# A change to a kernel

A Trainium2 kernel in Tile for eight cores. Each change is traced through the code before it is run; then its result is given, and at the end why.

## The inputs

From the reference program:

~~~python
kernel_name = 'mk_sandwich_d1_jaxref_r4_19a851'
~~~

The reference program's inputs, by name, type and shape, before any split over the cores:

~~~text
L0_attn_x: bfloat16 [4, 1024, 512]
L0_attn_time_decay: bfloat16 [512]
L0_attn_time_first: bfloat16 [512]
L0_attn_time_mix_k: bfloat16 [1, 1, 512]
L0_attn_time_mix_v: bfloat16 [1, 1, 512]
L0_attn_time_mix_r: bfloat16 [1, 1, 512]
L0_attn_Wk: bfloat16 [512, 512]
L0_attn_Wv: bfloat16 [512, 512]
L0_attn_Wr: bfloat16 [512, 512]
L0_attn_Wo: bfloat16 [512, 512]
L0_ffn_gate_w: bfloat16 [64, 512]
L0_ffn_e_bias: bfloat16 [64]
L0_ffn_w1: bfloat16 [64, 256, 512]
L0_ffn_w2: bfloat16 [64, 512, 256]
L0_ffn_shared_up_w: bfloat16 [1024, 512]
L0_ffn_shared_down_w: bfloat16 [512, 1024]
~~~

## The kernel

This version passes the check below. Parts that the changes do not touch are left out, as marked.

~~~python
from contextlib import ExitStack
import numpy as np
from concourse import bass, mybir
from concourse.kernels.custom_comms.operand import get_peer_info
from concourse.libnrt import PhysicalAddress, logical_to_physical_core_id
# ... lines 6 to 11 stand in the diff
    f = "L0_ffn_"
    return {
        p + "time_decay": ("hbm",),
        p + "time_first": ("hbm",),
# ... lines 16 to 21 left out
def _constants():
    i = np.arange(128)
    ident = np.eye(128)
    upper = (i[:, None] <= i[None, :]) * 1.0
    seg = i % 4 * 8 + i % 32 // 4
# ... lines 27 to 38 stand in the diff
    V, S, G, T, Y = nc.vector, nc.scalar, nc.gpsimd, nc.tensor, nc.sync
    I = {k.replace("L0_attn_", "").replace("L0_ffn_", "f_"): v for k, v in ins.items()}
# ... lines 41 to 61 stand in the diff
        gT = K.tile([128, 4, 64], BF, name="gT")
        w1T = K.tile([128, 4, 2048], BF, name="w1T")
        w2T = K.tile([128, 2, 4096], BF, name="w2T")
        xown = K.tile([128, 4, 512], BF, name="xown")
        ebias = K.tile([128, 64], F32, name="ebias")
        eb32 = K.tile([128, 64], F32, name="eb32")
        eb16 = K.tile([128, 64], BF, name="eb16")
        xall = D.tile([4096, 512], H16, name="xall")
        part = D.tile([5120, 512], BF, name="part")
# ... lines 71 to 76 stand in the diff
                in_=z[:].unsqueeze(1).to_broadcast([128, 4, 512]),
            )
        with tc.sbuf_pool(name="pa", bufs=1) as P, tc.sbuf_pool(name="pa2", bufs=2) as P2, tc.psum_pool(
            name="psa", bufs=2
        ) as PS, tc.psum_pool(name="psa1", bufs=1) as PS1:
            order = ExitStack()
            ET = mybir.EngineType
            order.enter_context(tc.manual_schedule(engines={ET.SP, ET.DVE, ET.Activation, ET.Pool, ET.PE}))
            xt = P.tile([128, 8, 512], BF, name="xt")
            vec = P.tile([16, 128], BF, name="vec")
            for n, k in enumerate(("time_mix_k", "time_mix_v", "time_mix_r")):
                G.dma_start(out=vec[4 * n : 4 * n + 4, :], in_=I[k].rearrange("a b (n p) -> (a b n) p", p=128))
            for n, k in enumerate(("time_decay", "time_first")):
                G.dma_start(out=vec[12 + 2 * n : 14 + 2 * n, :], in_=I[k].rearrange("(n p) -> n p", p=128))
            G.dma_start(out=eb16[:], in_=I["f_e_bias"].rearrange("(a e) -> a e", a=1).to_broadcast([128, 64]))
            for i in range(4):
                Y.dma_start(
                    out=xt[:, 2 * i : 2 * i + 2, :],
                    in_=I["x"][bass.ds(pid // 2, 1), 256 * i : 256 * i + 256, :].rearrange(
# ... lines 96 to 99 left out
            for k in ("Wk", "Wv", "Wr"):
                t = P.tile([128, 4, 256], BF, name="T" + k)
# ... lines 102 to 109 left out
            xn = P.tile([128, 8, 512], H16, name="xn")
            xnT = P.tile([128, 8, 4, 144], H16, name="xnT")
# ... lines 112 to 114 left out
            G.tensor_copy(idb[:], idh)
            G.memset(zero[:], 0.0)
            G.memset(xnT[:, 0, :, 15:16], 0.0)
            G.memset(ms[:, :, 0:1], NEG)
            G.memset(den[:, :, 0:1], 0.0)
            G.memset(num[:, :, 0:1], 0.0)
# ... lines 121 to 124 left out
            def moments(g):
                for i in (2 * g, 2 * g + 1):
                    V.bn_aggr(mv[:, i, :], st[:, i, :])
                sl = slice(2 * g, 2 * g + 2)
                S.activation(lnv[:, sl], mv[:, sl, 1], F.Ln, bias=eps)
                S.activation(rstd[:, sl], lnv[:, sl], F.Exp, scale=-0.5)
            def normalise(g):
                sl = slice(2 * g, 2 * g + 2)
                for i in (2 * g, 2 * g + 1):
                    V.tensor_scalar(xn[:, i, :], xt[:, i, :], mv[:, i, 0:1], rstd[:, i : i + 1], A.subtract, A.mult)
                Y.dma_start_transpose(
# ... lines 136 to 138 left out
                n = 2 if g < 3 else 1
                G.tensor_copy(xnT[:, 2 * g + 1 : 2 * g + 1 + n, :, 15], xnT[:, 2 * g : 2 * g + n, :, 143])
            warm = PS1.tile([128, 512], F32, name="warm")
            vps = PS1.tile([128, 16], BF, name="vps")
# ... lines 143 to 149 stand in the diff
            normalise(1)
            vt = P.tile([128, 16], F32, name="vt")
            V.tensor_copy(vt[:], vps[:])
            nvt = P.tile([128, 16], F32, name="nvt")
            V.tensor_scalar(nvt[:], vt[:], -1.0, 1.0, A.mult, A.add)
            wdec = P.tile([128, 2], F32, name="wdec")
            nwdec = P.tile([128, 2], F32, name="nwdec")
            S.activation(nwdec[:], vt[:, 12:14], F.Exp)
            G.tensor_scalar(wdec[:], nwdec[:], -1.0, None, A.mult)
            wb = P.tile([128, 2, 512], F32, name="wb")
            W1 = [P.tile([128, 4, 256], H16, name="W1_%d" % n) for n in range(3)]
            W2 = [P.tile([128, 4, 256], H16, name="W2_%d" % n) for n in range(3)]
            for c in range(4):
                V.tensor_scalar(W1[0][:, c, :], wT[0][:, c, :], vt[:, c : c + 1], None, A.mult)
            V.tensor_tensor(W2[0][:], wT[0][:], W1[0][:], A.subtract)
            for n in (1, 2):
                for c in range(4):
                    o = slice(4 * n + c, 4 * n + c + 1)
                    S.activation(W1[n][:, c, :], wT[n][:, c, :], F.Copy, scale=vt[:, o])
            for m in range(2):
                G.tensor_copy(wb[:, m, :], wdec[:, m : m + 1].to_broadcast([128, 512]))
            V.tensor_tensor(W2[1][:], wT[1][:], W1[1][:], A.subtract)
            stats(2)
            stats(3)
            Y.dma_start_transpose(woT[:], I["Wo"][:, :])
            Y.dma_start_transpose(gT[:], I["f_gate_w"][:, :])
            Y.dma_start_transpose(suT[:], I["f_shared_up_w"][:, :])
            normalise(2)
            normalise(3)
            for c in range(4):
                S.activation(W2[2][:, c, :], wT[2][:, c, :], F.Copy, scale=nvt[:, 8 + c : 9 + c])
            Y.dma_start_transpose(sdT[:], I["f_shared_down_w"][:, :])
            Y.dma_start_transpose(w1T[:], I["f_w1"][:, :, :].rearrange("e i d -> (e i) d"))
            Y.dma_start_transpose(w2T[:], I["f_w2"][:, :, :].rearrange("e d i -> (e d) i"))
# ... lines 184 to 189 stand in the diff
            units = [(th, m) for th in range(2) for m in range(2)]
            U = [{} for _ in units]
            def new(u, nm):
                U[u][nm] = P2.tile([128, 512], F32, name=nm)
                return U[u][nm][:]
            def project(u, ns=range(3)):
                th, m = units[u]
                for n in ns:
                    ps = PS.tile([128, 512], F32, name="proj%d" % n)
                    for c in range(4):
                        for W, o in ((W1, 16), (W2, 15)):
                            T.matmul(
# ... lines 202 to 206 left out
            def head(u):
                th, m = units[u]
                t0 = 512 * th
                prev, cur, ini = slice(t0, t0 + 512), slice(t0 + 1, t0 + 513), slice(t0, t0 + 1)
                k = U[u]["k"]
                V.tensor_tensor_scan(ms[:, m, cur], wb[:, m, :], k[:], ms[:, m, ini], A.add, A.max)
                d, e1, e2 = new(u, "d"), new(u, "e1"), new(u, "e2")
                V.tensor_tensor(d, k[:], ms[:, m, prev], A.subtract)
                S.activation(e1, d, F.Relu, bias=nwdec[:, m : m + 1])
                S.activation(e2, d, F.Relu, bias=wdec[:, m : m + 1], scale=-1.0)
                S.activation(e1, e1, F.Exp, scale=-1.0)
                S.activation(e2, e2, F.Exp, scale=-1.0)
            def weigh(u):
# ... lines 220 to 223 left out
                V.tensor_scalar(ee, d, vt[:, 14 + m : 15 + m], 25.0, A.add, A.min)
                S.activation(vs, v[:], F.Copy)
                S.activation(ee, ee, F.Exp)
                S.activation(er, r[:], F.Relu, bias=c18)
                S.activation(er, er, F.Exp, scale=-1.0, bias=c18)
                ev, aa = new(u, "ev"), new(u, "aa")
                G.tensor_tensor(ev, e2, vs, A.mult)
                G.tensor_tensor(aa, ee, vs, A.mult)
            def decay(u):
                th, m = units[u]
                t0 = 512 * th
                V.tensor_tensor_scan(
                    den[:, m, t0 + 1 : t0 + 513], U[u]["e1"][:], U[u]["e2"][:], den[:, m, t0 : t0 + 1], A.mult, A.add
                )
            def tail(u):
                th, m = units[u]
                t0 = 512 * th
                prev, cur, ini = slice(t0, t0 + 512), slice(t0 + 1, t0 + 513), slice(t0, t0 + 1)
                e1, e2, ee, er, ev, aa = (U[u][n][:] for n in ("e1", "e2", "ee", "er", "ev", "aa"))
                bb = new(u, "bb")
                W = V if u == 3 else G
                decay(u)
                V.tensor_tensor(bb, ee, den[:, m, prev], A.add)
                V.scalar_tensor_tensor(bb, er, 1.0, bb, A.add, A.mult)
                V.tensor_tensor_scan(num[:, m, cur], e1, ev, num[:, m, ini], A.mult, A.add)
                S.activation(bb, bb, F.Ln)
                S.activation(bb, bb, F.Exp, scale=-1.0)
                W.tensor_tensor(aa, aa, num[:, m, prev], A.add)
                W.tensor_tensor(
# ... lines 253 to 255 left out
                    A.mult,
# ... lines 257 to 260 left out
            project(2, [0])
            project(1, [1, 2])
            project(3, [0])
# ... lines 264 to 270 stand in the diff
            for u in range(4):
                if u == 2:
                    weigh(3)
                tail(u)
                if u == 2:
                    for _ in range(4):
                        T.matmul(warm[:], idh, rw[:, 4:8, 0, :], start=True, stop=True)
# ... lines 278 to 282 left out
            V.tensor_tensor(
                ebias[:].rearrange("p (q s e) -> p q s e", q=2, s=8), mixed(eb32[:]), mixed(tie), A.subtract
            )
            with tc.collective(replica_groups=GROUP, shared_outs=[rwr[:]], sems=1) as cc:
                (r0,) = cc.sems
                inc = cc.remote_dma_broadcast_einops(
                    rwr[:], rw[:].rearrange("p s m t -> p s (m t)"), remote_sem=r0, rearrange="R p S f -> S p R f"
                )
                cc.wait_inc(r0, inc, acquire=[rwr[:]])
            G.memset(zero2[:], 0.0)
            for i in range(2, 8):
                fill(i, zero2)
            order.close()
        with tc.sbuf_pool(name="keep2", bufs=1) as K2, tc.sbuf_pool(name="keep3", bufs=2) as K3:
            x1 = K2.tile([128, 4, 512], F32, name="x1")
            xf = K2.tile([128, 4, 512], H16, name="xf")
# ... lines 299 to 305 stand in the diff
            h2T = K2.tile([128, 8, 512], BF, name="h2T")
            def norm(mv_, rs_, src, pool):
                s6 = pool.tile([128, 6], F32, name="s6")
                V.bn_stats(s6[:], src)
                V.bn_aggr(mv_, s6[:])
                S.activation(rs_, mv_[:, 1:2], F.Ln, bias=eps)
                S.activation(rs_, rs_, F.Exp, scale=-0.5)
            order = ExitStack()
            order.enter_context(tc.manual_schedule(engines={ET.SP, ET.Pool, ET.PE, ET.DVE, ET.Activation}))
            banks = ExitStack()
            PD = banks.enter_context(tc.psum_pool(name="psl", bufs=5))
            PX = banks.enter_context(tc.psum_pool(name="psx", bufs=1))
            bank = lambda: PD.tile([128, 512], F32, name="sl")
            turned = lambda k: PX.tile([128, 4, 128], H16, name="xp%d" % k)
            def keep_warm(n):
                hold = PX.tile([128, 2, 128], F32, name="hp")
# ... lines 322 to 328 stand in the diff
                waste = P.tile([128, 512], H16, name="waste")
                mean2 = P.tile([128, 4], F32, name="mean2")
                rs2 = P.tile([128, 4], F32, name="rs2")
# ... lines 332 to 335 left out
                ops = [bank() for _ in range(4)]
                lps = {}
                for b in range(4):
                    for n in range(4):
                        h, m = n // 2, n % 2
                        T.matmul(
                            ops[b][:], rwr[:, 2 * b + h, 128 * m : 128 * m + 128], woT[:, n, :],
# ... lines 343 to 350 left out
                def deviation(w):
                    bs = slice(2 * w, 2 * w + 2)
                    S.activation(rs1[:, bs], mv1[:, bs, 1], F.Ln, bias=eps)
                    S.activation(rs1[:, bs], rs1[:, bs], F.Exp, scale=-0.5)
                def add_up(b):
                    V.scalar_tensor_tensor(
                        x1[:, b, :], ops[b][:], rs1[:, b : b + 1], xown[:, b, :], A.mult, A.add,
                        accum_out=sums[:, b : b + 1],
                    )
                    V.tensor_scalar(mean2[:, b : b + 1], sums[:, b : b + 1], -1.0 / 512, None, A.mult)
                def spread_of(w):
                    bs = slice(2 * w, 2 * w + 2)
                    for b in (2 * w, 2 * w + 1):
                        S.activation(
                            waste[:], x1[:, b, :], F.Square, bias=mean2[:, b : b + 1], accum_out=sqs[:, b : b + 1]
                        )
                    S.activation(rs2[:, bs], sqs[:, bs], F.Ln, scale=1.0 / 512, bias=eps)
                    S.activation(rs2[:, bs], rs2[:, bs], F.Exp, scale=-0.5)
                def scale(w):
                    b = 2 * w
                    if w:
                        V.tensor_tensor(nm2[:], mean2[:, b : b + 1], rs2[:, b : b + 1], A.mult)
                        S.activation(xf[:, b, :], x1[:, b, :], F.Identity, bias=nm2[:], scale=rs2[:, b : b + 1])
                    else:
                        V.tensor_scalar(xf[:, b, :], x1[:, b, :], mean2[:, b : b + 1], rs2[:, b : b + 1], A.add, A.mult)
                    b += 1
                    V.tensor_scalar(xf[:, b, :], x1[:, b, :], mean2[:, b : b + 1], rs2[:, b : b + 1], A.add, A.mult)
                def logits(w):
                    lps[w] = bank()[:, 0:128].rearrange("p (b e) -> p b e", b=2)
# ... lines 380 to 408 left out
                def route(w):
# ... lines 410 to 437 left out
                    gs, top, gm = new("gs", [2, 8]), new("top", [2, 8]), new("gm", [2, 8])
# ... lines 439 to 472 left out
                    for b in range(2):
                        for k, src in ((0, sel), (1, wn)):
                            T.matmul(
                                cps[:, b, k, :], src[:, b, :], UI[:, k, :], start=True, stop=True,
                                skip_group_check=True,
# ... lines 478 to 488 left out
                V.tensor_scalar(lead[:], total[:], -1.0 / 512, None, A.mult)
                S.activation(waste[:], ops[3][:], F.Square, bias=lead[:], accum_out=square3[:])
                add_up(1)
                V.tensor_scalar(mv1[:, 3, 1:2], square3[:], 1.0 / 512, None, A.mult)
                V.tensor_scalar(mv1[:, 3, 0:1], total[:], 1.0 / 512, None, A.mult)
# ... lines 494 to 498 left out
                scale(0)
                logits(0)
                scale(1)
# ... lines 502 to 506 left out
                for _ in range(5):
                    next(r0)
                next(r1)
                for _ in range(3):
# ... lines 511 to 514 left out
                for _ in range(7):
                    next(r0)
                for _ in range(40):
# ... lines 518 to 523 left out
                with tc.collective(replica_groups=GROUP, shared_outs=[xall[:], GQ[0][:], GQ[1][:]], sems=2) as cc:
                    s0, s1 = cc.sems
                    tot = inc = 0
                    for b in range(4):
                        tot += cc.remote_dma_broadcast_einops(
                            xall[1024 * b : 1024 * b + 1024, :], xf[:, b, :], remote_sem=s0, repeat="R p d -> S (R p) d"
                        )
                    for q in range(2):
                        inc += cc.remote_dma_broadcast_einops(
                            GQ[q][:].rearrange_multi_partition("(e r b) f -> e r b f", e=4, r=8),
                            cw[32 * q : 32 * q + 32], remote_sem=s1, rearrange="R (S e) b f -> S e R b f",
                        )
                    cc.wait_inc(s0, tot, acquire=[xall[:]])
                    cc.wait_inc(s1, inc, acquire=[GQ[0][:], GQ[1][:]])
# ... lines 538 to 550 stand in the diff
            G.memset(fin[:].rearrange("p a b c -> p (a b c)").bitcast(F32), 0.0)
            with tc.sbuf_pool(name="pc", bufs=1) as P, tc.sbuf_pool(name="pc2", bufs=2) as P2:
                order = ExitStack()
                order.enter_context(tc.manual_schedule(engines={ET.PE, ET.DVE, ET.Activation, ET.Pool}))
                stp = bank()
                for q in range(2):
                    T.matmul(stp[:, q : q + 1], tri, GQ[q][:, 127:128], start=True, stop=True, skip_group_check=True)
                start = P.tile([128, 2], F32, name="start")
                end = P.tile([128, 2], F32, name="end")
                V.tensor_copy(start[:], stp[:, 0:2])
# ... lines 561 to 570 stand in the diff
                    V.tensor_tensor(end[:, q : q + 1], sq, GQ[q][:, 127:128], A.add)
# ... lines 572 to 584 stand in the diff
                        )
# ... lines 586 to 600 stand in the diff
                    trow = bank()
                    T.matmul(trow[:], ones[:], diag[:, hs, :], start=True, stop=True)
                    S.activation(krow[:, hs, :], trow[:], F.Copy)
                sets = [(0, 4)] * 4 + [(4, 8)] * 4
# ... lines 605 to 613 stand in the diff
                        V.tensor_scalar(
                            same[e][:], krow[:, e + 1 : h, :], key[:, e : e + 1], 0.0, A.is_equal, A.add,
                            accum_out=later[:, e : e + 1],
# ... lines 617 to 629 stand in the diff
                    for c in range(4):
                        T.transpose(xp[:, c, :], xg[e][:, 128 * c : 128 * c + 128], idh)
                    xgT[e] = P2.tile([128, 4, 128], H16, name="xgT")
                    V.tensor_copy(xgT[e][:], xp[:])
                def up(e):
                    hp = PX.tile([128, 2, 128], F32, name="hp")
                    for i in range(2):
                        for c in range(4):
                            T.matmul(
# ... lines 639 to 642 left out
                    S.activation(rl[:], hp[:], F.Relu)
                    hT[e] = P2.tile([128, 2, 128], BF, name="hT")
                    S.activation(hT[e][:], rl[:], F.Square)
                def down(e):
                    yp = bank()
                    for i in range(2):
# ... lines 649 to 667 stand in the diff
                    for p in put[:g]:
                        tc.add_manual_dep(
                            ins, p.name,
                            mybir.DependencyInfo(mybir.DependencyClass.Sync, mybir.DependencyReason.DATA),
                            reason="adds to the rows of the first set",
# ... lines 673 to 679 stand in the diff
                    for e in es:
                        V.tensor_scalar(diag[:, e, :], idh, key[:, e : e + 1], None, A.mult)
                diagonal(1, 2, 3)
                for i in range(10):
                    if 0 < i < 7:
                        gather_t(i + 1)
                    if 0 <= i < 8:
                        up(i)
# ... lines 688 to 703 stand in the diff
                        down(i - 1)
                    if 0 <= i - 2 < 8:
                        store(i - 2)
                order.close()
            banks.close()
# ... lines 709 to 718 stand in the diff
                def shared_down(b):
                    for i in range(8):
# ... lines 721 to 743 stand in the diff
                        ft = P2.tile([128, 512], F32, name="ft")
                        nm = P2.tile([128, 1], F32, name="nm")
                        V.scalar_tensor_tensor(nm[:], m3[:, 0:1], -1.0, r3[:], A.mult, A.mult)
                        V.scalar_tensor_tensor(ft[:], fps[b][:], r3[:], xc[:, b, :], A.mult, A.add)
                        S.activation(outb[:, b, :], ft[:], F.Identity, bias=nm[:])
                    def deliver(bs, done):
                        for arm in tc.SwitchCoreId([ET.Pool], n=128):
                            rank = arm.logical % 8
                            def place(r):
                                core = arm.logical - rank + r
                                return PhysicalAddress.from_phys(
                                    logical_to_physical_core_id(core, arm.node_id_4), node_id=arm.node_id_4
                                )
                            lanes = lambda r: bin(get_peer_info(place(r), place(0)).peer_dma_mask).count("1")
                            peer = get_peer_info(arm.pa, place(0))
                            if rank:
                                for b in bs:
                                    cc.remote_dma(
                                        fin[:, b, rank, :], outb[:, b, :], remote_sem=cc.sems[4 + b],
                                        pid=peer.peer_pid, routing_id=arm.pa.rid,
                                        dma_engine_mask=peer.peer_dma_mask, local_sem=cc.sems[8],
                                    )
# ... lines 766 to 804 stand in the diff
                                )
~~~

## The check

Each version is built for the chip and then run in the instruction-level simulator with its race detector on. The run must end, and the outputs must be finite and agree with the reference within bounds. A version can fail by a data race, a semaphore race, a deadlock, NaN or inf, wrong values, a read of memory that it has not written, or a refusal by the build. The simulator fills memory that was never written with NaN and refuses most reads of bytes that still belong to an earlier tile. Tile gives a tile its slot at its first write; tiles of one tag take their slots in the order in which the code first writes them, while other ready work may be reordered; a deadlock over slots is found when the kernel is built.

## Change 1, to the kernel above

~~~diff
--- before.py
+++ after.py
@@ -6,6 +6,8 @@
 from concourse.mybir import AluOpType as A, ActivationFunctionType as F
 BF, F32, H16, U32 = mybir.dt.bfloat16, mybir.dt.float32, mybir.dt.float16, mybir.dt.uint32
 GROUP = [list(range(8))]
+ROWS = (128, 64, 32, 32)
+FIRST = (0, 1024, 1536, 1792)
 def input_shard_spec():
     a8 = ("core_a", "core_b", "hbm")
     p = "L0_attn_"
@@ -27,12 +29,22 @@
     tri = ((i[:, None] // 32 == i[None, :] // 32) & (seg[:, None] < seg[None, :])) * 1.0
     iota_row = np.tile(i[None, :], (128, 1)) * 1.0
     cols = np.stack(
-        [i, i + 1, i, i, seg * 128.0, np.ones(128), np.full(128, 1e-5), np.full(128, 18.0)], 1
+        [i, i + 1, i % 16 + 1, i, seg * 128.0, np.ones(128), np.full(128, 1e-5), np.full(128, 18.0)], 1
     )
+    batch, core = i % 4, i % 32 // 4
+    cell = np.stack([np.array(FIRST)[batch] + np.array(ROWS)[batch] * core, np.array(ROWS)[batch]], 1)
+    alike = (i[:, None] % 32 == i[None, :] % 32) * 1.0
+    c32 = np.arange(32)
+    pick = np.zeros((32, 11, 128))
+    for r in range(8):
+        pick[4 * r, r, :] = 1.0
+    for b in range(1, 4):
+        pick[:, 7 + b, :] = c32[:, None] == i[None, :] // 16 * 4 + b
     tie = np.tile((np.arange(64) * 2.0**-23)[None, :], (128, 1))
     return (
-        np.concatenate([upper, ident, tri, iota_row], 1).astype(np.float16),
-        np.concatenate([cols, tie, 3968.0 + i[:, None] + 128.0 * np.arange(8)[None, :]], 1).astype(np.float32),
+        np.concatenate([upper, ident, tri, iota_row, alike], 1).astype(np.float16),
+        np.concatenate([cols, tie, 3968.0 + i[:, None] + 128.0 * np.arange(8)[None, :], cell], 1).astype(np.float32),
+        pick.reshape(32, -1).astype(np.float16),
     )
 def kernel(tc, ins, outs):
     nc = tc.nc
@@ -41,21 +53,23 @@
     out = outs[0]
     pid = nc.partition_id()
     NEG = -1.0e38
-    halves, singles = _constants()
+    halves, singles, picks = _constants()
     consts = nc.inline_tensor(halves)
     columns = nc.inline_tensor(singles)
+    chooser = nc.inline_tensor(picks)
     with tc.sbuf_pool(name="keep", bufs=1) as K, tc.tile_pool(
         name="dram", bufs=1, space=bass.MemoryType.DRAM
     ) as D:
-        c16 = K.tile([128, 4, 128], H16, name="c16")
-        cst = K.tile([128, 80], F32, name="cst")
+        c16 = K.tile([128, 5, 128], H16, name="c16")
+        cst = K.tile([128, 82], F32, name="cst")
         idb = K.tile([128, 128], BF, name="idb")
         G.dma_start(out=c16[:], in_=consts[:, :].rearrange("p (n c) -> p n c", c=128))
         G.dma_start(out=cst[:], in_=columns[:, :])
         UI, idh, tri, iorow = c16[:, 0:2, :], c16[:, 1, :], c16[:, 2, :], c16[:, 3, :]
         col = lambda c: cst[:, c : c + 1]
-        iop, iop1, _, _, segb, one, eps, c18 = (col(c) for c in range(8))
+        iop, iop1, q16, _, segb, one, eps, c18 = (col(c) for c in range(8))
         tie, dum8 = cst[:, 8:72], cst[:, 72:80]
+        alike, limit = c16[:, 4, :], col(81)
         woT = K.tile([128, 4, 512], BF, name="woT")
         suT = K.tile([128, 4, 1024], BF, name="suT")
         sdT = K.tile([128, 8, 512], BF, name="sdT")
@@ -71,6 +85,7 @@
         zero = K.tile([128, 512], BF, name="zero")
         zero2 = K.tile([128, 512], BF, name="zero2")
         rwr = K.tile([128, 8, 256], H16, name="rwr")
+        pick = K.tile([32, 11, 128], H16, name="pick")
         def fill(i, z):
             Y.dma_start(
                 out=part[512 * i : 512 * i + 512, :].rearrange("(p a) d -> p a d", p=128),
@@ -143,7 +158,7 @@
             for i in range(20):
                 if i == 8:
                     T.transpose(vps[:], vec[:], idb[0:16, 0:16])
-                T.matmul(warm[:], idh, c16[:].rearrange("p n c -> p (n c)"), start=True, stop=True)
+                T.matmul(warm[:], idh, c16[:, 0:4, :].rearrange("p n c -> p (n c)"), start=True, stop=True)
             stats(0)
             stats(1)
             normalise(0)
@@ -184,6 +199,7 @@
             Y.dma_start(
                 out=xown[:], in_=I["x"][:, bass.ds(pid * 128, 128), :].rearrange("b p c -> p b c")
             )
+            Y.dma_start(out=pick[:], in_=chooser[:, :].rearrange("p (n c) -> p n c", c=128))
             fill(0, zero)
             fill(1, zero)
             rw = P.tile([128, 8, 2, 128], H16, name="rw")
@@ -264,7 +280,7 @@
             project(2, [1, 2])
             project(3, [1, 2])
             for _ in range(28):
-                T.matmul(warm[:], idh, c16[:].rearrange("p n c -> p (n c)"), start=True, stop=True)
+                T.matmul(warm[:], idh, c16[:, 0:4, :].rearrange("p n c -> p (n c)"), start=True, stop=True)
             head(0)
             weigh(0)
             head(1)
@@ -299,7 +315,7 @@
             xfT = K2.tile([128, 4, 512], H16, name="xfT")
             cw = K2.tile([64, 4, 256], H16, name="cw")
             GQ = [K2.tile([128, 256], H16, name="GQ%d" % q) for q in range(2)]
-            ex = K2.tile([128, 2], H16, name="ex")
+            ex = K2.tile([128, 3], H16, name="ex")
             mv1 = K2.tile([128, 4, 2], F32, name="mv1")
             rs1 = K2.tile([128, 4], F32, name="rs1")
             nm1 = K2.tile([128, 4], F32, name="nm1")
@@ -322,7 +338,8 @@
                 for _ in range(n):
                     T.matmul(hold[:], idh, c16[:, 0:2, :], start=True, stop=True)
             with tc.sbuf_pool(name="pb", bufs=1) as P:
-                G.tensor_copy(ex[:], cst[:, 4:6])
+                G.tensor_copy(ex[:, 0:2], cst[:, 4:6])
+                G.tensor_copy(ex[:, 2:3], cst[:, 80:81])
                 s6 = P.tile([128, 4, 6], F32, name="s6")
                 sums = P.tile([128, 4], F32, name="sums")
                 sqs = P.tile([128, 4], F32, name="sqs")
@@ -538,13 +555,14 @@
                 order.close()
                 V.tensor_tensor(nm1[:], mv1[:, :, 0], rs1[:], A.mult)
             recv = K2.tile([128, 4, 8, 512], BF, name="recv")
+            few_ = [None] + [K2.tile([128, ROWS[b] // 16, 512], BF, name="few%d" % b) for b in range(1, 4)]
             fin = K2.tile([128, 4, 8, 512], BF, name="fin")
             outb = K2.tile([128, 4, 512], BF, name="outb")
             ones = K2.tile([128, 128], H16, name="ones")
             G.memset(ones[:], 1.0)
             diag = K2.tile([128, 8, 128], H16, name="diag")
             spill = K2.tile([1, 1], mybir.dt.int32, name="spill")
-            V.memset(spill[:], 0)
+            tables = K2.tile([32, 136], H16, name="tables")
             later = K2.tile([128, 8], F32, name="later")
             G.memset(diag[:, 0, :], 0.0)
             G.memset(later[:], 0.0)
@@ -561,10 +579,13 @@
                 AA = [P.tile([128, 128], H16, name="AA%d" % q) for q in range(2)]
                 cum = [P.tile([128, 128], H16, name="cum%d" % q) for q in range(2)]
                 cnt = P.tile([128, 8], F32, name="cnt")
-                sv = P.tile([128, 8, 258], F32, name="sv")
+                sv = P.tile([128, 8, 131], F32, name="sv")
+                gv = P.tile([128, 8, 128], F32, name="gv")
+                val = P.tile([128, 8], F32, name="val")
+                rank = P.tile([128, 8], mybir.dt.int32, name="rank")
                 gate = P.tile([128, 8], F32, name="gate")
                 rows = [P.tile([128, 1], U32, name="rows%d" % e) for e in range(8)]
-                xg = [P.tile([128, 512], H16, name="xg%d" % e) for e in range(8)]
+                xg = [suT[:].rearrange("p a b -> p (a b)")[:, 512 * e : 512 * e + 512].bitcast(H16) for e in range(8)]
                 junk = P.tile([128, 8, 128], H16, name="junk")
                 def segments(q):
                     sq = start[:, q : q + 1]
@@ -572,13 +593,60 @@
                     S.activation(cum[q][:, 0:128], GQ[q][:, 0:128], F.Identity, bias=sq)
                     V.tensor_scalar(AA[q][:], iorow, sq, None, A.is_ge)
                     V.scalar_tensor_tensor(AA[q][:], iorow, end[:, q : q + 1], AA[q][:], A.is_lt, A.mult)
+                hit = [P.tile([128, 128], H16, name="hit%d" % q) for q in range(2)]
+                kept = [P.tile([128, 128], H16, name="kept%d" % q) for q in range(2)]
+                code = [P.tile([128, 128], H16, name="code%d" % q) for q in range(2)]
+                held = P.tile([128, 128], F32, name="held")
+                place_ = P.tile([128, 128], F32, name="place")
+                over = P.tile([128, 1], H16, name="over")
+                table = P.tile([128, 136], H16, name="table")
+                flag = P.tile([128, 1], F32, name="flag")
+                def places():
+                    for q in range(2):
+                        S.activation(hit[q][:, 0:1], GQ[q][:, 0:1], F.Copy)
+                        V.tensor_tensor(hit[q][:, 1:128], GQ[q][:, 1:128], GQ[q][:, 0:127], A.subtract)
+                        V.scalar_tensor_tensor(kept[q][:], cum[q][:], 128.5, hit[q][:], A.is_lt, A.mult)
+                    sums = bank()
+                    for q in range(2):
+                        T.matmul(sums[:, 0:128], alike, kept[q][:], start=(q == 0), stop=(q == 1))
+                    V.tensor_scalar(held[:], sums[:, 0:128], 1.0, None, A.min)
+                    V.tensor_tensor_scan(place_[:], ones[:], held[:], 0.0, A.mult, A.add)
+                    V.tensor_scalar(over[:], place_[:, 127:128], limit, None, A.is_gt)
+                    V.tensor_tensor(table[0:32, 0:128], place_[0:32, :], held[0:32, :], A.mult)
+                    T.matmul(sums[:, 256:257], ones[:], over[:], start=True, stop=True, skip_group_check=True)
+                    S.activation(table[0:32, 128:136], sums[0:32, 256:257].to_broadcast([32, 8]), F.Copy)
+                    for q in range(2):
+                        V.scalar_tensor_tensor(code[q][:], place_[:], 8.0, kept[q][:], A.mult, A.mult)
+                def tell():
+                    with tc.collective(replica_groups=GROUP, shared_outs=[tables[:]], sems=1) as cc:
+                        inc = cc.remote_dma_broadcast_einops(
+                            tables[:].rearrange_multi_partition("(r b) f -> r b f", r=8),
+                            table[0:32], remote_sem=cc.sems[0], rearrange="R (S b) f -> S R b f",
+                        )
+                        cc.wait_inc(cc.sems[0], inc, acquire=[tables[:]])
+                def weights(h):
+                    gp = bank()
+                    for e in range(4 * h, 4 * h + 4):
+                        q, j = e // 4, e % 4
+                        r = slice(32 * j, 32 * j + 32)
+                        for k, src in enumerate((GQ[q][:, 128:256], code[q])):
+                            T.matmul(
+                                gp[:, 128 * j : 128 * j + 128], AA[q][r, :], src[r, :], start=(k == 0), stop=(k == 1),
+                                tile_position=(32 * j, 0), skip_group_check=True,
+                            )
+                    S.activation(gv[:, 4 * h : 4 * h + 4, :], gp[:].rearrange("p (e t) -> p e t", e=4), F.Copy)
+                def settle():
+                    fl = bank()
+                    T.matmul(fl[:, 0:1], ones[0:32, :], tables[:, 128:129], start=True, stop=True)
+                    V.tensor_scalar(flag[:], fl[:, 0:1], 1.0, None, A.min)
+                    V.tensor_copy(spill[:], flag[0:1, :])
                 segments(0)
                 rest()
                 for e in range(8):
                     q, j = e // 4, e % 4
                     r = slice(32 * j, 32 * j + 32)
                     slp = bank()
-                    for o, src in ((0, cum[q][:, 0:128]), (128, GQ[q][:, 128:256]), (256, ex)):
+                    for o, src in ((0, cum[q][:, 0:128]), (128, ex)):
                         T.matmul(
                             slp[:, o : o + src.shape[1]], AA[q][r, :], src[r, :], start=True, stop=True,
                             tile_position=(32 * j, 0), skip_group_check=True,
@@ -586,15 +654,19 @@
                     if e % 4 == 1:
                         keep_warm(1)
                     V.tensor_scalar(junk[:, e, :], slp[:, 0:128], iop, 0.0, A.is_le, A.add, accum_out=cnt[:, e : e + 1])
-                    V.tensor_tensor(rows[e][:], cnt[:, e : e + 1], slp[:, 256:257], A.add)
-                    S.activation(sv[:, e, :], slp[:, 0:258], F.Copy)
-                    G.indirect_dma_start(xg[e][:], None, xall[:], bass.IndirectOffsetOnAxis(ap=rows[e][:], axis=0))
+                    V.tensor_tensor(rows[e][:], cnt[:, e : e + 1], slp[:, 128:129], A.add)
+                    S.activation(sv[:, e, :], slp[:, 0:131], F.Copy)
+                    G.indirect_dma_start(xg[e], None, xall[:], bass.IndirectOffsetOnAxis(ap=rows[e][:], axis=0))
                     if e == 1:
                         segments(1)
+                    if e == 2:
+                        places()
+                    if e == 4:
+                        tell()
                 keep_warm(4)
                 tok = P.tile([128, 8], F32, name="tok")
                 key = P.tile([128, 8], F32, name="key")
-                used = sv[:, :, 257]
+                used = sv[:, :, 129]
                 krow = P.tile([128, 8, 128], H16, name="krow")
                 def spread(h):
                     hs = slice(4 * h, 4 * h + 4)
@@ -605,9 +677,13 @@
                 same = [P.tile([128, max(sets[e][1] - e - 1, 1), 128], BF, name="same%d" % e) for e in range(8)]
                 dum = P.tile([128, 8], F32, name="dum")
                 dest = P.tile([128, 8], U32, name="dest")
+                near = P.tile([128, 8], F32, name="near")
                 def match(g, h):
                     gs = slice(g, h)
+                    V.scalar_tensor_tensor(near[:, gs], sv[:, gs, 130], -1.0, rank[:, gs], A.add, A.add)
+                    V.tensor_tensor(tok[:, gs], tok[:, gs], near[:, gs], A.subtract)
                     V.tensor_scalar(dum[:, gs], dum8[:, gs], 128.0, None, A.add)
+                    V.scalar_tensor_tensor(tok[:, gs], tok[:, gs], flag[:], near[:, gs], A.mult, A.add)
                     V.tensor_tensor(tok[:, gs], tok[:, gs], dum[:, gs], A.subtract)
                     V.tensor_tensor(tok[:, gs], tok[:, gs], used[:, gs], A.mult)
                     for e in range(g, h - 1):
@@ -617,13 +693,16 @@
                         )
                     V.scalar_tensor_tensor(tok[:, gs], later[:, gs], 0.5, tok[:, gs], A.is_lt, A.mult)
                     V.tensor_tensor(dest[:, gs], tok[:, gs], dum[:, gs], A.add)
-                def gates(*es):
-                    for e in es:
+                def gates(h):
+                    hs = slice(4 * h, 4 * h + 4)
+                    for e in range(4 * h, 4 * h + 4):
                         V.scalar_tensor_tensor(
-                            junk[:, e, :], sv[:, e, 0:128], iop1, sv[:, e, 128:256], A.is_equal, A.mult,
-                            accum_out=gate[:, e : e + 1],
-                        )
-                raw = [P.tile([128, 512], BF, name="raw%d" % e) for e in range(8)]
+                            junk[:, e, :], sv[:, e, 0:128], iop1, gv[:, e, :], A.is_equal, A.mult,
+                            accum_out=val[:, e : e + 1],
+                        )
+                    V.tensor_scalar(rank[:, hs], val[:, hs], 0.125, None, A.mult)
+                    V.scalar_tensor_tensor(gate[:, hs], rank[:, hs], -8.0, val[:, hs], A.mult, A.add)
+                raw = [(xown if e < 4 else woT)[:, e % 4, :] for e in range(8)]
                 xgT, hT, yp, put = {}, {}, {}, []
                 def gather_t(e):
                     xp = turned(e % 2)
@@ -649,19 +728,21 @@
                         T.matmul(
                             yp[:], hT[e][:, i, :], w2T[:, i, 512 * e : 512 * e + 512], start=(i == 0), stop=(i == 1)
                         )
-                    S.activation(raw[e][:], yp[:], F.Copy, scale=gate[:, e : e + 1])
+                    S.activation(raw[e], yp[:], F.Copy, scale=gate[:, e : e + 1])
                 def store(e):
-                    ys = raw[e]
+                    ys = xown if e < 4 else woT
+                    rows_ = raw[e]
                     g = sets[e][0]
                     if e > g:
                         acc = bank()
                         for f in range(g, e):
-                            T.matmul(acc[:], same[f][:, e - f - 1, :], raw[f][:], start=(f == g), stop=(f == e - 1))
+                            T.matmul(acc[:], same[f][:, e - f - 1, :], raw[f], start=(f == g), stop=(f == e - 1))
                         ys = P.tile([128, 512], BF, name="ys%d" % (e % 3))
-                        V.tensor_tensor(ys[:], acc[:], raw[e][:], A.add)
+                        V.tensor_tensor(ys[:], acc[:], raw[e], A.add)
+                        rows_ = ys[:]
                     how = dict(compute_op=A.add) if g else {}
                     ins = G.indirect_dma_start(
-                        part[:], bass.IndirectOffsetOnAxis(ap=dest[:, e : e + 1], axis=0), ys[:], None, **how
+                        part[:], bass.IndirectOffsetOnAxis(ap=dest[:, e : e + 1], axis=0), rows_, None, **how
                     ).ins
                     for p in put[g:]:
                         tc.declare_no_dep(ins, p, reason="the rows of a set of experts are distinct")
@@ -673,7 +754,7 @@
                         )
                     put.append(ins)
                 gather_t(0)
-                V.tensor_tensor(tok[:], cnt[:], sv[:, :, 256], A.add)
+                V.tensor_tensor(tok[:], cnt[:], sv[:, :, 128], A.add)
                 V.scalar_tensor_tensor(key[:], tok[:], 2048.0, used, A.add, A.mult)
                 V.tensor_scalar(key[:], key[:], 4096.0, None, A.subtract)
                 def diagonal(*es):
@@ -688,16 +769,19 @@
                     if i == 0:
                         gather_t(1)
                     if i == 0:
-                        gates(0, 1)
+                        weights(0)
+                        gates(0)
                         spread(0)
                     if i == 1:
+                        settle()
                         match(0, 4)
                     if i == 2:
                         diagonal(4, 5, 6, 7)
                     if i == 3:
                         spread(1)
-                    if i in (1, 2, 3):
-                        gates(2 * i, 2 * i + 1)
+                    if i == 2:
+                        weights(1)
+                        gates(1)
                     if i == 4:
                         match(4, 8)
                     if 0 <= i - 1 < 8:
@@ -709,10 +793,31 @@
             many = nc.values_load(spill[0:1, 0:1], min_val=0, max_val=8)
             with tc.sbuf_pool(name="pd", bufs=1) as P, tc.sbuf_pool(name="pd2", bufs=2) as P2, tc.psum_pool(
                 name="psd", bufs=1
-            ) as PS:
+            ) as PS, tc.psum_pool(name="psd2", bufs=2) as PS2:
                 xc = P.tile([128, 4, 512], F32, name="xc")
                 fps = [PS.tile([128, 512], F32, name="fps%d" % b) for b in range(4)]
                 idle = PS.tile([128, 256], F32, name="idle")
+                choice = P.tile([128, 16, 128], BF, name="choice")
+                at = (0, 8, 12, 14, 16)
+                def choose():
+                    for b in range(4):
+                        n = 8 if b == 0 else 1
+                        o = 0 if b == 0 else 7 + b
+                        for k in range(0, n, 4):
+                            m = min(n - k, 4)
+                            cp = PS2.tile([128, 4, 128], F32, name="cp")
+                            for j in range(m):
+                                T.matmul(
+                                    cp[:, j, :], pick[:, o + k + j, :], tables[:, 0:128], start=True, stop=True,
+                                    skip_group_check=True,
+                                )
+                            if b == 0:
+                                V.tensor_scalar(choice[:, k : k + 4, :], cp[:], iop1, None, A.is_equal)
+                            else:
+                                for h in range(at[b + 1] - at[b]):
+                                    V.tensor_scalar(
+                                        choice[:, at[b] + h, :], cp[:, 0, :], -16.0 * h, q16, A.add, A.is_equal
+                                    )
                 def hold_clock(n):
                     for _ in range(n):
                         T.matmul(idle[:], idh, c16[:, 0:2, :], start=True, stop=True)
@@ -721,23 +826,44 @@
                         T.matmul(
                             fps[b][:], h2T[:, i, 128 * b : 128 * b + 128], sdT[:, i, :], start=(i == 0), stop=False
                         )
-                with tc.collective(replica_groups=GROUP, shared_outs=[recv[:], fin[:]], sems=9) as cc:
-                    def exchange(b):
-                        inc = cc.remote_dma_broadcast_einops(
-                            recv[:, b], part[1024 * b : 1024 * b + 1024, :], remote_sem=cc.sems[b],
-                            rearrange="R (S p) d -> S p R d",
-                        )
+                with tc.collective(replica_groups=GROUP, shared_outs=[recv[:], fin[:], few_[1][:], few_[2][:], few_[3][:]], sems=9) as cc:
+                    def behind(puts):
                         sent = nc.cur_bb.bb.instructions[-1]
-                        for p in put:
+                        for p in puts:
                             tc.add_manual_dep(
                                 sent, p.name,
                                 mybir.DependencyInfo(mybir.DependencyClass.Sync, mybir.DependencyReason.DATA),
                                 reason="all rows are in place",
                             )
+                    def exchange(b):
+                        inc = cc.remote_dma_broadcast_einops(
+                            recv[:, b], part[1024 * b : 1024 * b + 1024, :], remote_sem=cc.sems[b],
+                            rearrange="R (S p) d -> S p R d",
+                        )
+                        behind(put)
                         cc.wait_inc(cc.sems[b], inc, acquire=[recv[:, b]])
-                    def finish(b):
-                        for r in range(8):
-                            T.matmul(fps[b][:], idb[:], recv[:, b, r, :], start=False, stop=(r == 7))
+                    def exchange_few(b):
+                        n, n16 = ROWS[b], ROWS[b] // 16
+                        src = part[FIRST[b] : FIRST[b] + 8 * n, :]
+                        if b == 0:
+                            inc = cc.remote_dma_broadcast_einops(
+                                recv[:, 0], src, remote_sem=cc.sems[0], rearrange="R (S p) d -> S p R d"
+                            )
+                        else:
+                            inc = cc.remote_dma_broadcast_einops(
+                                few_[b][:].rearrange_multi_partition("(r q) h d -> r q h d", r=8),
+                                src.rearrange("(s h q) d -> s h q d", s=8, q=16),
+                                remote_sem=cc.sems[b], rearrange="R S h q d -> S R q h d",
+                            )
+                        behind(put)
+                        cc.wait_inc(cc.sems[b], inc, acquire=[few_[b][:] if b else recv[:, 0]])
+                    def finish(b, few):
+                        n = at[b + 1] - at[b] if few else 8
+                        for r in range(n):
+                            T.matmul(
+                                fps[b][:], choice[:, at[b] + r, :] if few else idb[:], (few_[b] if few and b else recv[:, b])[:, r, :],
+                                start=False, stop=(r == n - 1),
+                            )
                         m3 = P2.tile([128, 2], F32, name="m3")
                         r3 = P2.tile([128, 1], F32, name="r3")
                         norm(m3[:], r3[:], fps[b][:], P2)
@@ -766,39 +892,31 @@
                                 if done:
                                     cc.wait_inc(cc.sems[8], 4 * lanes(rank), acquire_for_writing=[outb[:]])
                             elif done:
-                                for b in range(4):
+                                for b in (3, 2, 1, 0):
                                     cc.wait_inc(cc.sems[4 + b], sum(lanes(r) for r in range(1, 8)), acquire=[fin[:, b]])
-                    def combine():
+                    def combine(few):
                         order = ExitStack()
                         order.enter_context(tc.manual_schedule(engines={ET.DVE, ET.Activation, ET.PE}))
-                        for b in range(3):
+                        for b in (3, 2, 1, 0):
+                            (exchange_few if few else exchange)(b)
+                        if few:
+                            choose()
+                        for b in (3, 2, 1, 0):
                             shared_down(b)
-                        for b in range(4):
+                        for b in (3, 2, 1, 0):
                             V.tensor_scalar(xc[:, b, :], x1[:, b, :], nm1[:, b : b + 1], None, A.subtract)
-                        exchange(0)
-                        exchange(1)
-                        exchange(2)
-                        finish(0)
+                        for b in (3, 2, 1, 0):
+                            finish(b, few)
                         order.close()
-                        deliver([0], False)
-                        order = ExitStack()
-                        order.enter_context(tc.manual_schedule(engines={ET.DVE, ET.Activation, ET.PE}))
-                        exchange(3)
-                        shared_down(3)
-                        for b in range(1, 4):
-                            finish(b)
-                            if b < 3:
-                                hold_clock(8 * b)
-                        order.close()
-                        deliver([1, 2, 3], True)
+                        deliver((3, 2, 1, 0), True)
                     with tc.If(many > 0) as which:
-                        combine()
+                        combine(False)
                     with which.Else():
-                        combine()
+                        combine(True)
                 for arm in tc.SwitchCoreId([ET.SP], n=128):
                     if arm.logical % 8 == 0:
                         with tc.manual_schedule(engines={ET.SP}):
-                            for b in range(4):
+                            for b in (3, 2, 1, 0):
                                 Y.dma_start(out=out[b, 0:128, :], in_=outb[:, b, :])
                                 Y.dma_start(
                                     out=out[b, 128:1024, :].rearrange("(r p) c -> p r c", p=128), in_=fin[:, b, 1:8, :]
~~~

### Trace

1. Hunks in order.
 - Constants: `ROWS`, `FIRST`; column 2 becomes i%16+1; adds `cell`, `alike`, `pick`. `c16` grows to 5 blocks, `cst` to 82 columns.
 - `pick` tile loaded on SP; warm matmuls cut to `c16[:, 0:4, :]`; `ex` gains a column.
 - `few_`, `tables` added; `V.memset(spill)` removed; `sv` shrinks to 131; `xg` moves onto `suT`, `raw` onto `xown` and `woT`.
 - New helpers `places`, `tell`, `weights`, `settle`; `match` and `gates` rewritten.
 - Last phase: `choice`, `cp` banks, `exchange_few`, one `deliver`, batches from 3 down to 0.

2. Constants. `singles` has 8+64+8+2 = 82 columns, and `halves` 5·128 = 640, matching both tiles. `limit = col(81)` is ROWS and `cst[:, 80:81]` is the cell base. The largest base is 1792+32·7 = 2016, exact in fp16 `ex`. Picks reshape to [32, 1408] = 11·128, which the DMA unpacks. The warm operand keeps 4·128 = 512 columns, one bank. Closed.

3. `xg` over `suT`: does a gather overwrite weights still in use? `suT` holds 4·1024 bf16, and 8 slices of 512 fill it exactly; the bitcast keeps 2 bytes. The gathers stand after `rest()`. The body that reads `suT` for the shared up projection is left out, but Tile orders a write after earlier reads of the same tile. The printed `shared_down` of the later phase reads only `h2T` and `sdT`. No failure follows from the printed lines.

4. `raw` over `xown` and `woT`. `xown` is last read in printed code by `add_up`, and `woT` by the `ops` matmuls, both in the previous phase. `down(e)` writes `raw[e]` before `store` reads it: at e=0 `rows_ = xown[:, 0, :]`, at e=4 `woT[:, 0, :]`, at e=7 `woT[:, 3, :]`. Each slice has one writer. Closed.

5. `places()` at e=2. `segments(0)` and, at e=1, `segments(1)` have written `cum[0]` and `cum[1]`. `hit` is the difference of the inclusive counts; `kept` drops slots above 128. `alike` adds partitions with equal i%32, so `held` marks tokens of one core and batch. Only `table[0:32]` is written, and only `table[0:32]` is sent. Its columns 0:128 come from V and 128:136 from ScalarE, so every byte has a writer. The second matmul into `sums` at column 256 follows the closed group of K=128 matmuls; its reads are tracked through the tile. Closed.

6. `tell`: sender R sends rows (S b), and receiver S stores them at 4R+b. This fills 8·4 = 32 rows, all of `tables`. `wait_inc` acquires `tables[:]` before `settle` and `choose` read it. Every core adds the same eight senders' overflow counts, so all take the same arm of `If`. `spill` is written by `V.tensor_copy` before `values_load`, so its lost memset leaves no unwritten read.

7. `match`: is rank ready? `gates(0)` at i=0 precedes `match(0, 4)` at i=1; `gates(1)` at i=2 precedes `match(4, 8)` at i=4. `code` reaches 128·8 = 1024, exact in fp16; `rank` divides by 8 and the gate is the remainder. With flag 0, `tok` becomes base−1+rank; unused slots are sent to `dum`. Arithmetic holds for gates below 4.

8. `choose`: batch 0 uses `pick[4r, r]`. For b=1..3 column p selects row 4·(p//16)+b, and `-16h` compared with `q16` picks rows h·16+q. `at` gives 8, 4, 2, 2 blocks, equal to ROWS/16 (and 8 cores for batch 0). `few_[b]` is laid out (r q) h d, the same order. PSUM holds 4 `fps`, 1 `idle`, 2 `cp`: seven banks of eight. The `cp` matmuls all read partitions 0..31, one row tile. Closed.

9. `deliver` now runs once with four batches: the local count `4 * lanes(rank)` equals four sends, and each `sems[4+b]` gets one send from each of seven peers. Closed.

10. `weights(h)`: what separates its matmuls? The lines are `gp = bank()` once, then
 `T.matmul(gp[:, 128 * j : 128 * j + 128], AA[q][r, :], src[r, :], ..., tile_position=(32 * j, 0), ...)`.
 With h=0: e=0 uses partitions 0..31, position (0,0), columns 0..127; e=1 uses 32..63, position (32,0), columns 128..255; e=2 position (64,0), columns 256..383; e=3 position (96,0), columns 384..511. All are fp32 in one 2 KiB bank, across all 128 output partitions. Four different row tiles therefore write one bank and the same quadrants.

11. Can they overlap in time? The Trainium skill's TensorE page says that matmuls in distinct row groups run concurrently, starting about 4 ns apart. The second e=0 matmul (`k=1`) and the first e=1 matmul are neighbours in the queue with nothing between them. The PSUM page says that two TensorE writes from different row tiles of one tiling mode into one bank × quadrant raise a collision, and leaves the synchronisation to software.

12. Does Tile order them? Bank tracking serialises pairs of different engines; two TensorE instructions get queue order only, which does not suffice across row tiles. No data dependency asks for a wait either. `skip_group_check=True` lifts only the group check.

13. Does the older loop share this? There `slp = bank()` is taken afresh for each e, and its matmuls all use position (32j, 0) for that one j. Each row tile has its own bank, so the new sharing arises only in `gp`. h=1 repeats it with q=1.

14. Space: `pc` loses 8 KiB of `xg`, 8 KiB of `raw` and about 4 KiB of `sv`, against 4 KiB of `gv` and small tiles; `few_` adds 8 KiB. No build refusal is visible.

15. Weighing: dataflow, shapes and semaphore counts close. The `gp` bank written by four row tiles with no wait does not close, and it is met in `weights(0)` at i=0 of the expert loop on every run. The forecast is a PSUM bank conflict between TensorE writes that nothing orders.

Verdict before the run: it fails with a data race (chance of passing: 13 in 100).

### Result

The version failed with a data race.

~~~text
concourse.bass_interp.WorkerRaceCondition: Worker process crashed during simulation: 1 (exit code 1), 2 (exit code 1), 3 (exit code 1), 4 (exit code 1), 5 (exit code 1), 6 (exit code 1), 7 (exit code 1), 8 (exit code 1)
Worker 1 raised bass_rust.PsumBankConflict: PSUM bank conflict (core 0): PE WRITE(sl_1154) and the earlier PE WRITE(sl_1154) both use PSUM bank 0, partitions 0-31, and nothing orders them: the earlier instruction is PE instruction #656 and engine PE is only synchronized with PE instructions through #628. PSUM collision: two Tensor Engine matmuls from different row tiles (stationary operands at SBUF partitions 0 and 32, tiling mode 32x128) write the same PSUM bank quadrant (partitions 0-127 and 0-127) without ordering. The PE array runs different row tiles of one tiling mode concurrently; on tr [cut]
Prior Instruction I-1156 :  PE Matmult out=[dt.float32@sl_1154_set:[[512, 128], [1, 128]]] in=[dt.float16@code0_987_set:[[128, 32], [1, 128]], dt.float16@AA0_964_set:[[128, 32], [1, 128]]] start_tensor_calc=False stop_tensor_calc=True tile_size=(32, 128) tile_position=(0, 0) ldweights=False  layer=timed_kernel
Current Instruction I-1157 :  PE Matmult out=[dt.float32@sl_1154_set+128:[[512, 128], [1, 128]]] in=[dt.float16@GQ0_576_set+8320:[[256, 32], [1, 128]], dt.float16@AA0_964_set+4096:[[128, 32], [1, 128]]] start_tensor_calc=True stop_tensor_calc=False tile_size=(32, 128) tile_position=(32, 0) ldweights=False  layer=timed_kernel
Prior Instruction Traceback:
File "kernel.py", line 772, in kernel
weights(0)
File "kernel.py", line 633, in weights
T.matmul(
~~~

## Trying a fix

Step 10 found this fault: I-1156 is the `code0` matmul of e=0 at position (0, 0), I-1157 the `GQ0` matmul of e=1 at (32, 0), both in `sl_1154`. One bank and one copy per expert supply the missing separation, as `slp` does.

~~~diff
--- before.py
+++ after.py
@@ -626,14 +626,14 @@
                         cc.wait_inc(cc.sems[0], inc, acquire=[tables[:]])
                 def weights(h):
-                    gp = bank()
                     for e in range(4 * h, 4 * h + 4):
+                        gp = bank()
                         q, j = e // 4, e % 4
                         r = slice(32 * j, 32 * j + 32)
                         for k, src in enumerate((GQ[q][:, 128:256], code[q])):
                             T.matmul(
-                                gp[:, 128 * j : 128 * j + 128], AA[q][r, :], src[r, :], start=(k == 0), stop=(k == 1),
+                                gp[:, 0:128], AA[q][r, :], src[r, :], start=(k == 0), stop=(k == 1),
                                 tile_position=(32 * j, 0), skip_group_check=True,
                             )
-                    S.activation(gv[:, 4 * h : 4 * h + 4, :], gp[:].rearrange("p (e t) -> p e t", e=4), F.Copy)
+                        S.activation(gv[:, e, :], gp[:, 0:128], F.Copy)
                 def settle():
                     fl = bank()
~~~

Each `gp` now holds one row tile, and a slot of tag `sl` is written again only after the ScalarE copy that reads it. Every bank is released within its own turn, so five slots suffice and no new space is needed. `gates` still reads all of `gv[:, e, :]`. The main risk is a second fault in the new send of `tables` or in the later exchange, which the first stop would have hidden. Chance of passing: 66 in 100.

The patched version passed the check.

The run confirms that one bank per expert ends the collision, and that the forecast's feared second fault does not appear in this check; the patched version was not run on a chip. The patch cures the fault: a `gp` bank is written by one row tile, and different experts may still overlap in different banks. It gives up the one copy for four experts. The printed code shows no second place to mend.

## Why change 1 failed

The deciding rule stands on the Trainium skill's PSUM page: TensorE writes from different row tiles of one tiling mode into one bank × quadrant must be ordered by software. Before the change the printed matmuls with a row position wrote `slp`, a fresh bank for each expert, and that protected them. A chip would be harmed: the page reports error 1004 for such writes at four or more fp32 columns, and here there are 128.

The trace in hindsight. The forecast was right. Steps 10 to 13 decided it and hold; step 11 picked the very pair that the message names, and step 13 rightly set the older `slp` loop apart.

Step 4 stops short at e=7: `rows_` starts as `woT[:, 3, :]` there, and `store` then replaces it by `ys[:]`. Step 3 rested on left-out lines for the read of `suT`. The patched version passed with the lines of steps 3 to 9 unchanged. Of the space in step 14 nothing changed either, since `gv` stays.

To carry over. When small-K matmuls at different `tile_position` rows are gathered into one PSUM tile, check that row tiles of one tiling mode whose outputs fall in the same quadrants have a bank each, or a wait or an explicit drain between them; disjoint columns and queue order do not separate them.
